# A change to a kernel

A Trainium2 kernel in raw Bass. Each change is traced through the code before it is run; then its result is given, and at the end why.

## The inputs

From the reference program:

~~~python
kernel_name = 'mk_gnn_ffn_d1_gnn_r8_4e9784'
~~~

The reference program's inputs, by name, type and shape:

~~~text
x: float32 [2500, 256]
src: int32 [42500]
dst: int32 [42500]
edge_type_8: int32 [42500]
L0_gnn_W1: float32 [8, 256, 256]
L0_gnn_self_w1: float32 [256, 256]
L0_gnn_b1: float32 [256]
L0_gnn_W2: float32 [8, 256, 256]
L0_gnn_self_w2: float32 [256, 256]
L0_gnn_b2: float32 [256]
L0_ffn_Wr: float32 [256, 8]
L0_ffn_br: float32 [8]
L0_ffn_W1: float32 [8, 256, 512]
L0_ffn_b1: float32 [8, 512]
L0_ffn_W2: float32 [8, 512, 256]
L0_ffn_b2: float32 [8, 256]
L0_ffn_gamma: float32 [256]
L0_ffn_beta: float32 [256]
~~~

## The kernel

This version passes the check below. Parts that the changes do not touch are left out, as marked.

~~~python
from contextlib import ExitStack
import numpy as np
import concourse.bass as bass
from concourse import mybir
F32 = mybir.dt.float32
I32 = mybir.dt.int32
F16 = mybir.dt.float16
U32 = mybir.dt.uint32
ALU = mybir.AluOpType
ACT = mybir.ActivationFunctionType
AX = mybir.AxisListType
DVE_ENGINE = mybir.EngineType.DVE
P = 128
N, D, R, E = 2500, 256, 8, 42500
F, NE = 512, 8
LN_EPS = 1e-5
CAPACITY = float(-(-N * 5 // (4 * NE)))
EC = 128
NCH = -(-E // EC)
CFULL = E // EC
CLAST = E - CFULL * EC
ROWS = -(-NCH // P)
CTAIL = NCH - (ROWS - 1) * P
NEWTON = [1.0, -0.5, 0.0625, -0.5 * 0.0625 ** 3]
RSQRT_N = 10
TAIL_N = 4 + RSQRT_N
TAIL_PARTS = 5 + RSQRT_N
RSQRT_STEPS = 12
TN = 125
NT = N // TN
assert NT * TN == N
WIN = 12
SC = R * WIN
NCOL = N + WIN
GC = 16
NG = NCH // GC
CREST = NCH - NG * GC
AHEAD = 3
LAG = 2
LIN = (3, 16)
GR = 8
SR = 4
NHALF = 2 * NG + 2
PASSES = -(-N // WIN)
GEN_PARTS = [(0, NCH // 2), (NCH // 2, NCH)]
BASE_MAX = NCOL - WIN
MM_CREDIT = 16
ADD_CREDIT = SR
INVALID = 65536.0
RSQRT_MAGIC = float(0x5F3759DF)
KT = D // P
FT = F // P
FH = F // 2
WSCALE = 64.0
FG = 4 * TN
HR = 4
FGROUPS = N // FG
assert FGROUPS * FG == N and FGROUPS % 2 == 1
def ready_chunks(t):
    return GC * (t + LAG)
def slot_uses(slot):
    return (NCH - slot + GR - 1) // GR
def program(nc, x, src, dst, etype, gW, gS, gB, Wr, br, W1, b1, W2, b2, gamma, beta, out):
    lnx = nc.dram_tensor("lnx", [N, D], F32, kind="Internal").ap()
    h1 = nc.dram_tensor("h1", [N, D], F32, kind="Internal").ap()
    table = [lnx, h1]
    ctx = ExitStack()
    with ctx:
        def sb(name, shape, dt=F32):
            return ctx.enter_context(nc.sbuf_tensor(name, shape, dt))
        def sem(name):
            return ctx.enter_context(nc.semaphore(name))
        agg = sb("agg", [P, KT, R, NCOL])
        bulk = sb("bulk", [P, KT * (R + 1) + 3, D])
        W = bulk[:, 0:KT * (R + 1), :]
        hout = bulk[:, KT * (R + 1), :]
        resid = bulk[:, KT * (R + 1) + 1, :]
        selfrow = bulk[:, KT * (R + 1) + 2, :]
        ring = sb("ring", [P, GR * D + SR * SC])
        gath = [ring[:, i * D:(i + 1) * D] for i in range(GR)]
        onehot = [ring[:, GR * D + i * SC:GR * D + (i + 1) * SC] for i in range(SR)]
        edge_i = ring[:, 0:3 * ROWS * P].bitcast(I32).rearrange("p (a j e) -> p a j e", a=3, j=ROWS)
        stage = sb("stage", [P, KT * R, TN])
# ... lines 84 to 86 left out
        xft32 = sb("xft32", [P, KT, TN])
        keyT = sb("keyT", [P, NCH])
        idx = sb("idx", [P, NCH], I32)
        idx_slot = sb("idx_slot", [P, 2 * GR], I32)
        base_row = sb("base_row", [1, ROWS * P], I32)
        ident = sb("ident", [P, P])
# ... lines 93 to 99 left out
        pchunk = [ctx.enter_context(nc.psum_tensor(f"pchunk{i}", [P, 512], F32)) for i in range(SR)]
        plin = ctx.enter_context(nc.psum_tensor("plin", [P, 512], F32))
        ptr = ctx.enter_context(nc.psum_tensor("ptr", [P, 512], F32))
        pxf = ctx.enter_context(nc.psum_tensor("pxf", [P, 512], F32))
        pmisc = ctx.enter_context(nc.psum_tensor("pmisc", [P, 512], F32))
        edges_in = [sem(f"edges_in{a}") for a in range(3)]
        x_in = [sem(f"x_in{i}") for i in range(3)]
        consts = sem("consts")
        consts_v = sem("consts_v")
        edge_clear = sem("edge_clear")
        cleared = sem("cleared")
# ... lines 111 to 126 left out
        idx_ready = sem("idx_ready")
        gathered = [sem(f"gathered{i}") for i in range(GR)]
        onehot_ready = sem("onehot_ready")
        chunk_mm = sem("chunk_mm")
        chunk_add = sem("chunk_add")
        self_in = sem("self_in")
        self_turned = sem("self_turned")
# ... lines 134 to 208 left out
        def x1_view(t, m):
            return agg[0:m, 0, 0:4, bass.ds(TN * t, 64)]
        def xf_view(t, m):
            return agg[0:m, 0, 4:8, bass.ds(TN * t, 64)]
        xfT = [agg[:, 1, h, 0:N].bitcast(F16).rearrange("p (t s n) -> p t s n", s=2, n=TN) for h in range(KT)]
        late = agg[:, 1, KT:R, :].rearrange("p r n -> p (r n)")
        at = 0
        def carve(cols):
            nonlocal at
            at += cols
            assert at <= (R - KT) * NCOL
            return late[:, at - cols:at]
        w1s = carve(2 * KT * F).bitcast(F16).rearrange("p (e s k f) -> p e s k f", e=2, s=2, k=KT)
        w2s = carve(2 * FT * D).bitcast(F16).rearrange("p (e s k d) -> p e s k d", e=2, s=2, k=FT)
        hid = carve(2 * 2 * FT * FG).bitcast(F16).rearrange("p (b k s n) -> p b k s n", b=2, k=2 * FT, s=2)
        flat = bulk[:, :, :].rearrange("p t d -> p (t d)")
        w1e = flat[:, 0:2 * KT * F].rearrange("p (e k f) -> p e k f", e=2, k=KT)
        w2e = flat[:, 2 * KT * F:2 * KT * F + 2 * FT * D].rearrange("p (e k d) -> p e k d", e=2, k=FT)
# ... lines 227 to 233 left out
        ln_stats = ln_cols[:, 0:6 * NT].rearrange("p (t s) -> p t s", s=6)
        ln_mv = ln_cols[:, 6 * NT:8 * NT].rearrange("p (t s) -> p t s", s=2)
        ln_rs = ln_cols[:, 8 * NT:9 * NT]
        ln_var = ln_cols[:, 9 * NT:10 * NT]
        ln_tmp = ln_cols[:, 10 * NT:11 * NT]
        ln_shift = ln_cols[:, 11 * NT:12 * NT]
# ... lines 240 to 242 left out
        def general(eng, L, chunk, windows=()):
            for i, (c0, c1) in enumerate(GEN_PARTS):
                s = len(GEN_PARTS) * L + i
                if i > 0:
                    eng.wait_ge(gen_add[s - 1], PASSES * c0 + 1)
                    for own in windows:
                        eng.wait_ge(own[s - 1], (PASSES + 1) * c0 + 1)
                with eng.Fori(0, c1 - c0) as c:
                    chunk(s, c0, c)
        block = ctx.enter_context(nc.Block())
        def rsqrt_steps(eng, step, y, v, var, tmp):
            yi, vi = y.bitcast(I32), v.bitcast(I32)
            step(eng.tensor_scalar(v, var, LN_EPS, None, ALU.add))
            step(eng.tensor_scalar(yi, vi, 1, None, ALU.arith_shift_right))
            step(eng.tensor_scalar(yi, yi, -1.0, RSQRT_MAGIC, ALU.mult, ALU.add))
            for _ in range(3):
                step(eng.tensor_tensor(tmp, y, y, ALU.mult))
                step(eng.scalar_tensor_tensor(out=tmp, in0=tmp, scalar=-0.5, in1=v, op0=ALU.mult, op1=ALU.mult))
                step(eng.scalar_tensor_tensor(out=y, in0=tmp, scalar=1.5, in1=y, op0=ALU.add, op1=ALU.mult))
# ... lines 262 to 275 left out
        XB = [(0, 7), (7, 14), (14, NT)]
        XACT = 17
        def load_x(eng, b):
            t0, t1 = XB[b]
            eng.dma_start(bulk[0:TN, t0:t1, :],
                          x[t0 * TN:t1 * TN, :].rearrange("(t p) d -> p t d", p=TN)).then_inc(x_in[b], 16)
        @block.sync
        def _(eng):
# ... lines 284 to 300 left out
            for b, (t0, t1) in enumerate(XB):
# ... lines 302 to 304 left out
                eng.dma_start(lnx[t0 * TN:t1 * TN, :].rearrange("(t p) d -> p t d", p=TN),
                              bulk[0:TN, t0:t1, :]).then_inc(lnx_out, 16)
            def load_weights(L):
                eng.dma_start(W[:, 0:KT * R, :], gW[L].rearrange("r (h p) o -> p (r h) o", p=P)).then_inc(w_in, 16)
                eng.dma_start(W[:, KT * R:, :], gS[L].rearrange("(h p) o -> p h o", p=P)).then_inc(w_in, 16)
                eng.dma_start(gbias[:, :], gB[L].rearrange("(a d) -> a d", a=1)).then_inc(w_in, 16)
            def load_rows(L, t, m):
                T = L * NT + t
                eng.wait_ge(self_turned, T + 1)
                eng.dma_start(selfrow[0:m, :], table[L][bass.ds(TN * t, m), :]).then_inc(self_in, 16)
                if L == 1:
                    eng.wait_ge(x1_ready, t + 1)
                    eng.dma_start(resid[0:m, :], x[bass.ds(TN * t, m), :]).then_inc(resid_in, 16)
            def store_h(t, m):
                eng.wait_ge(h_ready, t + 2)
                eng.dma_start(h1[bass.ds(TN * t, m), :], hout[0:m, :]).then_inc(h_out, 16)
# ... lines 321 to 361 left out
        def order_check(eng):
            n = [0]
            def step(ins):
                n[0] += 1
                ins.then_inc(checks, 1)
                eng.wait_ge(checks, n[0])
# ... lines 368 to 372 left out
            step(eng.tensor_scalar(emax, emax, float(WIN - 1), 0.0, ALU.subtract, ALU.max))
            step(eng.tensor_tensor(emax, emax, ebound, ALU.add))
            for j in range(ROWS):
                m = P if j < ROWS - 1 else CTAIL
                ins = eng.tensor_tensor(echk[0:m, j:j + 1], emax[0:m, j:j + 1], eupper[0:m, j:j + 1], ALU.add)
            step(ins)
            for j in range(1, ROWS):
                step(eng.tensor_tensor(echk[:, 0:1], echk[:, 0:1], echk[:, j:j + 1], ALU.add))
            eng.sem_inc(check_ready, 1)
        @block.gpsimd
        def _(eng):
            eng.memset(ident[:, :], 0.0).then_inc(consts, 1)
            eng.iota(pattern_i[:, :], pattern=[[1, R], [R, WIN]], base=0, channel_multiplier=0).then_inc(consts, 1)
            eng.iota(ebound_i[:, :], pattern=[[P, ROWS]], base=-GC * (LAG - 1), channel_multiplier=1).then_inc(consts, 1)
            eng.iota(eupper_i[:, :], pattern=[[P, ROWS]], base=0, channel_multiplier=1).then_inc(consts, 1)
            eng.wait_ge(consts, 1)
# ... lines 389 to 395 left out
            for j in range(ROWS):
                eng.tensor_scalar(edge_f[:, 0, j, :], edge_f[:, 0, j, :], emin[:, j:j + 1], float(R),
                                  ALU.subtract, ALU.mult).then_inc(keys, 1)
            eng.wait_ge(keys, ROWS)
            eng.tensor_tensor(edge_f[:, 1, :, :], edge_f[:, 1, :, :], edge_f[:, 0, :, :],
                              ALU.add).then_inc(rows_ready, 1)
            eng.wait_ge(edges_ready, 1)
            bad = eng.value_load(order_bad, min_val=0, max_val=1)
            with eng.If(bad == 0):
                for L in range(2):
                    def gather(g, j):
                        s = j % GR
                        eng.wait_ge(idx_ready, L * NHALF + 2 * g + j // GR + 1)
                        eng.wait_ge(chunk_mm, MM_CREDIT + L * NCH + GC * g + j - GR + 1)
                        eng.sem_inc(passed, 1)
                        eng.indirect_dma_start(out=gath[s], out_offset=None, in_=table[L][:, :],
                                               in_offset=bass.IndirectOffsetOnAxis(
                                                   ap=idx_slot[:, j:j + 1], axis=0)).then_inc(gathered[s], 16)
                    if L == 0:
                        eng.wait_ge(lnx_out, 48)
                    else:
                        eng.wait_ge(h_out, 16 * NT + 16)
                    with eng.Fori(0, NG) as g:
                        for j in range(GC):
                            gather(g, j)
                    for j in range(CREST):
                        gather(NG, j)
            with eng.Else():
                for L in range(2):
                    if L == 0:
                        eng.wait_ge(lnx_out, 48)
                    else:
                        eng.wait_ge(h_out, 16 * NT + 16)
                    def chunk(s, c0, c):
                        eng.wait_ge(gen_mm[s], PASSES * c + 1)
                        eng.tensor_copy(idx_slot[:, 0:1], idx[:, bass.ds(c0 + c, 1)]).then_inc(gen_idx, 1)
                        eng.wait_ge(gen_idx, L * NCH + c0 + c + 1)
                        eng.sem_inc(passed, 1)
                        eng.indirect_dma_start(out=gath[0], out_offset=None, in_=table[L][:, :],
                                               in_offset=bass.IndirectOffsetOnAxis(
                                                   ap=idx_slot[:, 0:1], axis=0)).then_inc(gen_in, 16)
                    general(eng, L, chunk)
            def add_beta(t, m):
                x1 = x1_view(t, m)
                eng.wait_ge(xf_ready, t + 1)
                eng.sem_inc(passed, 1)
                eng.tensor_tensor(x1, x1, bet[0:m, :].rearrange("p (a b) -> p a b", a=4), ALU.add).then_inc(beta_added, 1)
            eng.wait_ge(beta_in, 16)
            with eng.Fori(0, NT - 1) as t:
                add_beta(t, TN)
            add_beta(NT - 1, TN)
            def lows(q, buf, m):
                for k in range(2 * FT):
                    eng.wait_ge(high_ready, 2 * FT * q + k + 1)
                    eng.tensor_tensor(hid[:, buf, k, 1, 0:m], g32[k % HR][:, 0:m], hid[:, buf, k, 0, 0:m],
                                      ALU.subtract).then_inc(low_ready, 1)
# ... lines 452 to 456 left out
        def _(eng):
            load_x(eng, 0)
            load_x(eng, 1)
            eng.wait_ge(consts_v, 1)
            eng.activation(agg[:, :, :, N:NCOL].rearrange("p h r n -> p (h r) n"),
                           zero.to_broadcast([P, KT * R, WIN]), ACT.Copy)
            eng.activation(agg[:, :, :, 0:AHEAD * TN].rearrange("p h r n -> p (h r) n"),
                           zero.to_broadcast([P, KT * R, AHEAD * TN]), ACT.Copy).then_inc(cleared, 1)
            for b, (t0, t1) in enumerate(XB):
                eng.wait_ge(ln_stat, b + 1)
                for t in range(t0, min(t1, XACT)):
                    m = TN
                    ins = eng.activation(bulk[0:m, t, :], bulk[0:m, t, :], ACT.Identity, bias=ln_shift[0:m, t:t + 1],
                                         scale=ln_rs[0:m, t:t + 1])
                ins.then_inc(ln_ready, 1)
            def turn_self(L, t, m):
                T = L * NT + t
                eng.wait_ge(self_turned, T + 2)
                eng.wait_ge(lin_done, T + 1)
                eng.activation(selfT[:, :, 0:m], ptr[:, 0:KT * m].rearrange("p (k n) -> p k n", k=KT),
                               ACT.Copy).then_inc(selfT_ready, 1)
            def stage_tile(L, t, m):
                T = L * NT + t
                eng.wait_ge(lin_done, T + 1)
                for h in range(KT):
                    eng.activation(stage[:, h * R:(h + 1) * R, 0:m], agg[:, h, :, bass.ds(TN * t, m)],
                                   ACT.Copy).then_inc(staged, 1)
            def relu_rows(t, m):
                eng.wait_ge(lin_done, t + 2)
                eng.wait_ge(h_out, 16 * t + 16)
                eng.activation(hout[0:m, :], plin[0:m, 0:D], ACT.Relu).then_inc(h_ready, 1)
            def keep_xfT(t, m):
                eng.wait_ge(xf_turned, t + 2)
                eng.wait_ge(xfT_ready, t + 1)
                for h in range(KT):
                    eng.activation(xft32[:, h, 0:m], pxf[:, h * TN:h * TN + m], ACT.Identity,
                                   accum_out=colsum[:, h, bass.ds(t, 1)])
                for h in range(KT):
                    ins = eng.activation(xfT[h][:, bass.ds(t, 1), 0, 0:m].rearrange("p a n -> p (a n)"),
                                         pxf[:, h * TN:h * TN + m], ACT.Copy)
                ins.then_inc(xf_high, 1)
            def clear_columns(t, tiles):
                eng.activation(agg[:, :, :, bass.ds(TN * t, TN * tiles)].rearrange("p h r n -> p (h r) n"),
                               zero.to_broadcast([P, KT * R, TN * tiles]), ACT.Copy).then_inc(cleared, 1)
            def copy_indices(L, half, c0, cols):
                eng.wait_ge(chunk_mm, MM_CREDIT + L * NCH + c0 - GR)
                eng.activation(idx_slot[:, half * GR:half * GR + cols], idx[:, bass.ds(c0, cols)],
                               ACT.Copy).then_inc(idx_ready, 1)
            eng.wait_ge(edges_ready, 1)
            bad = eng.value_load(order_bad, min_val=0, max_val=1)
            with eng.If(bad == 0):
                for L in range(2):
                    def group(g, lin=None, end=None, clear=False, copies=(GR, GR), first=False):
                        if lin is not None:
                            turn_self(L, lin, TN)
                            eng.wait_ge(chunk_add, ADD_CREDIT + L * NCH + ready_chunks(lin))
                            stage_tile(L, lin, TN)
                        if copies:
                            copy_indices(L, 0, GC * g + GC, copies[0])
                        if clear:
                            clear_columns(g + AHEAD, 1)
                        if first:
                            clear_columns(0, AHEAD)
                        if L == 1 and end is not None:
                            keep_xfT(end, TN)
                        if L == 0 and lin is not None:
                            relu_rows(lin, TN)
                        if copies:
                            copy_indices(L, 1, GC * g + GC + GR, copies[1])
                    if L == 1:
                        eng.wait_ge(chunk_mm, MM_CREDIT + NCH)
                    copy_indices(L, 0, 0, GR)
                    copy_indices(L, 1, GR, GR)
                    group(0, clear=True)
                    group(1, clear=True)
                    group(2, lin=0, clear=True)
                    with eng.Fori(3, NT - AHEAD) as g:
                        group(g, lin=g - LAG, end=g - LAG - 1, clear=True)
                    for g in range(NT - AHEAD, NG - 1):
                        group(g, lin=g - LAG, end=g - LAG - 1)
                    group(NG - 1, lin=NT - 3, end=NT - 4, copies=(GR, CREST - GR))
                    group(NG, lin=NT - 2, end=NT - 3, copies=None, first=(L == 0))
                    if L == 1:
                        turn_self(L, NT - 1, TN)
                        eng.wait_ge(chunk_add, ADD_CREDIT + L * NCH + NCH)
                        stage_tile(L, NT - 1, TN)
                        keep_xfT(NT - 2, TN)
                        keep_xfT(NT - 1, TN)
                    else:
                        turn_self(L, NT - 1, TN)
                        eng.wait_ge(chunk_add, ADD_CREDIT + L * NCH + NCH)
                        stage_tile(L, NT - 1, TN)
                        relu_rows(NT - 1, TN)
            with eng.Else():
                for L in range(2):
                    eng.wait_ge(gen_add[2 * L + 1], PASSES * (NCH - GEN_PARTS[1][0]) + 1)
                    def tile(t, m):
                        turn_self(L, t, m)
                        stage_tile(L, t, m)
                        if L == 0:
                            relu_rows(t, m)
                        else:
                            keep_xfT(t, m)
                    with eng.Fori(0, NT - 1) as t:
                        tile(t, TN)
                    tile(NT - 1, TN)
            eng.wait_ge(route, ROUTE_LOGITS)
            eng.activation(ex, lg, ACT.Exp, accum_out=rsum).then_inc(route_act, 1)
            eng.wait_ge(route, ROUTE_SCALED)
            eng.activation(ex, lg, ACT.Exp, accum_out=rsum).then_inc(route_act, 1)
            eng.wait_ge(route, ROUTE_DIFF)
            eng.activation(ex[:, 0:2], lg[:, 0:2], ACT.Exp, accum_out=rsum).then_inc(route_act, 1)
            eng.wait_ge(route_act, 3)
            eng.activation(r1, zero[0:1, :, 0], ACT.Gelu).then_inc(route_act, 1)
            for b in range(4):
                e, cols = b // 2, slice(b % 2 * FH, (b % 2 + 1) * FH)
                eng.wait_ge(expert_in[b], 16)
                eng.activation(w1s[:, e, 0, :, cols], w1e[:, e, :, cols], ACT.Copy, scale=WSCALE).then_inc(w1_ready[b], 1)
            eng.wait_ge(b1_ready, 1)
            def gelu(q, buf, m):
                for k in range(2 * FT):
                    eng.wait_ge(up_done, 2 * FT * q + k + 1)
                    eng.wait_ge(low_ready, 2 * FT * q + k + 1)
                    eng.activation(g32[k % HR][:, 0:m], pchunk[k % SR][:, 0:m], ACT.Gelu, bias=b1T[:, k:k + 1],
                                   scale=1.0 / WSCALE).then_inc(gelu_done, 1)
                    eng.wait_ge(gelu_done, SR + 2 * FT * q + k + 1)
                    eng.activation(hid[:, buf, k, 0, 0:m], g32[k % HR][:, 0:m], ACT.Copy).then_inc(high_ready, 1)
# ... lines 584 to 588 left out
        def _(eng):
# ... lines 590 to 592 left out
            for n, (a, j) in enumerate(blocks):
                m = P if j < ROWS - 1 else CTAIL
                if n >= SR:
                    eng.wait_ge(turned_out, n - SR + 1)
# ... lines 597 to 604 left out
            def turn_self(L, t, m):
                T = L * NT + t
                eng.wait_ge(self_in, 16 * T + 16)
                eng.wait_ge(selfT_ready, T + 1)
                for h in range(KT):
                    ins = eng.transpose(ptr[:, h * m:(h + 1) * m], selfrow[0:m, h * P:(h + 1) * P], ident[0:m, 0:m])
                ins.then_inc(self_turned, 1)
            def products(L, t, m, k0, k1):
                T = L * NT + t
                for k in range(k0, k1):
                    if k == 0:
                        if L == 0:
                            eng.wait_ge(h_ready, t + 1)
                        else:
                            eng.wait_ge(h_ready, NT + 1)
                            eng.wait_ge(tail, TAIL_N * t + 1)
                        eng.matmul(plin[0:m, 0:D], ones[0:1, 0:m], gbias[0:1, :], start=True, stop=False)
                    elif k <= KT:
                        if k == 1:
                            eng.wait_ge(selfT_ready, T + 2)
                        eng.matmul(plin[0:m, 0:D], selfT[:, k - 1, 0:m], W[:, KT * R + k - 1, :], start=False, stop=False)
                    else:
                        h, r = (k - KT - 1) // R, (k - KT - 1) % R
                        if r == 0:
                            eng.wait_ge(staged, KT * T + h + 1)
                        ins = eng.matmul(plin[0:m, 0:D], stage[:, h * R + r, 0:m], W[:, KT * r + h, :],
                                         start=False, stop=(k == KT * (R + 1)))
                        if k == KT * (R + 1):
                            ins.then_inc(lin_done, 1)
            STEPS = KT * (R + 1) + 1
            def turn_xf(t, m):
                eng.wait_ge(xf_ready, t + 1)
                eng.wait_ge(xfT_ready, t + 1)
                for h in range(KT):
                    ins = eng.transpose(pxf[:, h * TN:h * TN + m], hout[0:m, h * P:(h + 1) * P], ident[0:m, 0:m])
                ins.then_inc(xf_turned, 1)
            with eng.If(bad == 0):
                for L in range(2):
                    def chunk(g, j):
                        s = j % GR
                        first = j // GR + 1 + L * slot_uses(s)
                        eng.wait_ge(gathered[s], 16 * (2 * g + first))
                        eng.wait_ge(onehot_ready, L * NCH + GC * g + j + 1)
                        eng.wait_ge(chunk_add, L * NCH + GC * g + j + 1)
                        for h in range(KT):
                            ins = eng.matmul(pchunk[j % SR][:, h * SC:(h + 1) * SC], gath[s][:, h * P:(h + 1) * P],
                                             onehot[j % SR], start=True, stop=True)
                        ins.then_inc(chunk_mm, 1)
                    def group(g, chunks, lin=None, end=None):
                        for j in range(chunks):
                            chunk(g, j)
                            if j == 10 and L == 1 and end is not None:
                                turn_xf(end, TN)
                            if lin is None:
                                continue
                            if j == 0:
                                turn_self(L, lin, TN)
                            if j == LIN[0] - 1:
                                products(L, lin, TN, 0, KT + 1)
                            if LIN[0] <= j < LIN[1]:
                                done, left = j - LIN[0], min(chunks, LIN[1]) - LIN[0]
                                products(L, lin, TN, KT + 1 + KT * R * done // left, KT + 1 + KT * R * (done + 1) // left)
                    eng.wait_ge(chunk_add, ADD_CREDIT + L * NCH)
                    group(0, GC)
                    group(1, GC)
                    eng.wait_ge(w_in, 48 * (L + 1))
                    group(2, GC, lin=0)
                    with eng.Fori(3, NG) as g:
                        group(g, GC, lin=g - LAG, end=g - LAG - 1)
                    group(NG, CREST, lin=NT - 2, end=NT - 3)
                    turn_self(L, NT - 1, TN)
                    products(L, NT - 1, TN, 0, STEPS)
                    if L == 1:
                        turn_xf(NT - 2, TN)
                        turn_xf(NT - 1, TN)
            with eng.Else():
                for L in range(2):
                    def chunk(s, c0, c):
                        eng.wait_ge(gen_in, 16 * (L * NCH + c0 + c) + 16)
                        eng.sem_inc(passed_p, 1)
                        with eng.Fori(0, PASSES) as k:
                            eng.wait_ge(gen_hot[s], PASSES * c + k + 1)
                            eng.wait_ge(gen_add[s], PASSES * c + k + 1)
                            for h in range(KT):
                                ins = eng.matmul(pchunk[0][:, h * SC:(h + 1) * SC], gath[0][:, h * P:(h + 1) * P],
                                                 onehot[0], start=True, stop=True)
                            ins.then_inc(gen_mm[s], 1)
                    general(eng, L, chunk)
                    eng.wait_ge(w_in, 48 * (L + 1))
                    def tile(t, m):
                        turn_self(L, t, m)
                        products(L, t, m, 0, STEPS)
                        if L == 1:
                            turn_xf(t, m)
# ... lines 699 to 709 left out
            def up(q, m, first=False):
                for k in range(2 * FT):
                    e, f = k // FT, k % FT
                    if first and f % 2 == 0:
                        eng.wait_ge(w1_ready[k // 2], 2)
                    eng.wait_ge(gelu_done, 2 * FT * q + k + 1)
# ... lines 716 to 723 left out
                    ins.then_inc(up_done, 1)
                    if first and k == 0:
                        eng.wait_ge(b1_in, 32)
                        eng.transpose(ptr[:, 0:2 * FT], b1rows[0:2 * FT, :], ident[0:2 * FT, 0:2 * FT]).then_inc(b1_turned, 1)
            def down(q, buf, tiles):
                for i, mt in enumerate(tiles):
                    eng.wait_ge(y_read, 4 * q + i + 1)
                    for k in range(2 * FT):
                        if i == 0:
                            eng.wait_ge(low_ready, HR + 2 * FT * q + k + 1)
                        for sh, sw in ((0, 0), (0, 1), (1, 0)):
                            ins = eng.matmul(ybank[i][0:mt, 0:D], hid[:, buf, k, sh, i * TN:i * TN + mt],
                                             w2s[:, k // FT, sw, k % FT, :],
                                             start=(k == 0 and sh == 0 and sw == 0),
                                             stop=(k == 2 * FT - 1 and sh == 1))
                    ins.then_inc(down_done, 1)
            eng.wait_ge(xfT_ready, NT + 1)
            up(0, FG, first=True)
            eng.wait_ge(w2_ready, 1)
            with eng.Fori(0, (FGROUPS - 1) // 2) as u:
                up(2 * u + 1, FG)
                down(2 * u, 0, [TN] * 4)
                up(2 * u + 2, FG)
                down(2 * u + 1, 1, [TN] * 4)
            down(FGROUPS - 1, 0, [TN] * 4)
        @block.vector
        def _(eng):
            eng.memset(edge_i[:, 0, ROWS - 1, :], 0)
            eng.memset(edge_i[:, 2, ROWS - 1, :], 0)
            eng.memset(edge_i[:, 1, ROWS - 1, :], int(INVALID)).then_inc(edge_clear, 1)
            eng.memset(small[:, 126:127], 0.0).then_inc(consts_v, 1)
            eng.memset(ones[:, :], 1.0).then_inc(consts_v, 1)
            eng.memset(echk[:, :], 0.0).then_inc(consts_v, 1)
            eng.memset(ln_mv[:, NT - 1, :], 1.0).then_inc(consts_v, 1)
            eng.sem_inc(chunk_mm, MM_CREDIT)
            eng.sem_inc(chunk_add, ADD_CREDIT)
            for s in (self_turned, selfT_ready, lin_done, h_ready, x1_ready, xfT_ready, xf_turned, *gen_mm, *gen_add, *gen_win, *gen_key):
                eng.sem_inc(s, 1)
            for s in (h_out, *o_out):
                eng.sem_inc(s, 16)
            eng.sem_inc(gelu_done, SR)
            eng.sem_inc(y_read, 4)
            eng.sem_inc(tail, TAIL_N)
            eng.sem_inc(low_ready, HR)
            count = [0]
            def step(ins):
                count[0] += 1
                ins.then_inc(pro, 1)
                eng.wait_ge(pro, count[0])
            def bases():
                eng.wait_ge(lists_f, 1)
                eng.tensor_reduce(emin, edge_f[:, 0, :, :], AX.X, ALU.min).then_inc(pro, 1)
                count[0] += 1
                step(eng.tensor_reduce(emax, edge_f[:, 0, :, :], AX.X, ALU.max))
                eng.sem_inc(base_ready, 1)
            eng.wait_ge(consts, 5)
            step(eng.tensor_scalar(ebound_i, ebound_i, GC.bit_length() - 1, None, ALU.arith_shift_right))
            step(eng.tensor_scalar(eupper_i, eupper_i, GC.bit_length() - 1, None, ALU.arith_shift_right))
            step(eng.tensor_scalar(ebound, ebound_i, float(TN), None, ALU.mult))
            step(eng.tensor_scalar(eupper, eupper_i, float(TN), float(AHEAD * TN - WIN), ALU.mult, ALU.add))
            step(eng.tensor_copy(pattern[:, :], pattern_i[:, :]))
            eng.wait_ge(consts_v, 4)
            def rows(t):
                return TN if t < NT - 1 else TN
            def stats_of(t):
                return eng.bn_stats(ln_stats[0:rows(t), t, :], bulk[0:rows(t), t, :])
            def scale(b, meanwhile=()):
                t0, t1 = XB[b]
                rest = list(meanwhile)
                def step_and(ins):
                    count[0] += 1
                    ins.then_inc(pro, 1)
                    if rest:
                        rest.pop(0)()
                    eng.wait_ge(pro, count[0])
                for t in range(t0, t1):
                    ins = eng.bn_aggr(ln_mv[0:rows(t), t, :], ln_stats[0:rows(t), t, :])
                step_and(ins)
                rsqrt_steps(eng, step_and, ln_rs[0:TN, t0:t1], ln_var[0:TN, t0:t1], ln_mv[0:TN, t0:t1, 1],
                            ln_tmp[0:TN, t0:t1])
                assert not rest
                eng.scalar_tensor_tensor(out=ln_shift[0:TN, t0:t1], in0=ln_mv[0:TN, t0:t1, 0], scalar=-1.0,
                                         in1=ln_rs[0:TN, t0:t1], op0=ALU.mult, op1=ALU.mult).then_inc(ln_stat, 1)
            eng.wait_ge(x_in[0], 16)
            for t in range(*XB[0]):
                ins = stats_of(t)
            step(ins)
            for b in range(2):
                eng.wait_ge(x_in[b + 1], 16)
                scale(b, meanwhile=[lambda t=t: stats_of(t).then_inc(ln_stats_in, 1) for t in range(*XB[b + 1])])
                if b == 0:
                    bases()
                eng.wait_ge(ln_stats_in, XB[b + 1][1] - XB[1][0])
            scale(2)
            eng.wait_ge(ln_stat, 3)
            for t in range(XACT, NT):
                ins = eng.tensor_scalar(bulk[0:rows(t), t, :], bulk[0:rows(t), t, :], ln_rs[0:rows(t), t:t + 1],
                                        ln_shift[0:rows(t), t:t + 1], ALU.mult, ALU.add)
            ins.then_inc(ln_ready_v, 1)
            blocks = [(a, j) for a in range(2) for j in range(ROWS)]
            for n, (a, j) in enumerate(blocks):
                m = P if j < ROWS - 1 else CTAIL
                eng.wait_ge(rows_turned, n + 1)
                to = keyT if a == 0 else idx
                ins = eng.tensor_copy(to[:, j * P:j * P + m], pchunk[n % SR][:, 0:m]).then_inc(turned_out, 1)
            eng.wait_ge(rows_turned, len(blocks) + 2)
            step(eng.tensor_copy(base_row[:, :], plin[0:1, 0:ROWS * P]))
            step(eng.tensor_reduce(r1, ptr[0:1, 0:P], AX.X, ALU.max))
            step(eng.tensor_scalar(order_bad, r1, 0.5, None, ALU.is_gt))
            eng.wait_ge(turned_out, len(blocks))
            eng.sem_inc(edges_ready, 1)
            bad = eng.value_load(order_bad, min_val=0, max_val=1)
            def tile_tail(t, m, part):
                def after(k):
                    eng.wait_ge(tail, TAIL_N * (t + 1) + k)
                if part == 0:
                    eng.wait_ge(lin_done, NT + t + 2)
                    eng.wait_ge(resid_in, 16 * t + 16)
                    eng.tensor_tensor(resid[0:m, :], plin[0:m, 0:D], resid[0:m, :], ALU.add).then_inc(tail, 1)
                elif part == 1:
                    after(1)
                    eng.bn_stats(stats[0:m, :], resid[0:m, :]).then_inc(tail, 1)
                elif part == 2:
                    after(2)
                    eng.sem_inc(passed_v, 1)
                    eng.bn_aggr(mv[0:m, :], stats[0:m, :]).then_inc(tail, 1)
                elif part < 3 + RSQRT_N:
                    after(part)
                    rsqrt_step(eng, part - 3, m).then_inc(tail, 1)
                    if part == 3:
                        eng.tensor_copy(x1_view(t, m), resid[0:m, :].rearrange("p (a b) -> p a b", a=4)).then_inc(x1_ready, 1)
                elif part == 3 + RSQRT_N:
# ... lines 856 to 858 left out
                    eng.tensor_scalar(hout[0:m, :].rearrange("p (a b) -> p a b", a=4), x1_view(t, m), mv[0:m, 0:1],
                                      rs[0:m, :], ALU.subtract, ALU.mult).then_inc(tail, 1)
                else:
                    after(part)
                    eng.tensor_copy(xf_view(t, m), hout[0:m, :].rearrange("p (a b) -> p a b", a=4)).then_inc(xf_ready, 1)
            def split_xfT(t, m):
                eng.wait_ge(xf_high, t + 1)
                for h in range(KT):
                    to = xfT[h][:, bass.ds(t, 1), :, 0:m]
                    ins = eng.tensor_tensor(to[:, :, 1, :].rearrange("p a n -> p (a n)"), xft32[:, h, 0:m],
                                            to[:, :, 0, :].rearrange("p a n -> p (a n)"), ALU.subtract)
                ins.then_inc(xfT_ready, 1)
            with eng.If(bad == 0):
                for L in range(2):
                    def one_hot(g, j):
                        eng.tensor_scalar(onehot[j % SR], pattern[:, :], keyT[:, bass.ds(GC * g + j, 1)], None,
                                          ALU.is_equal).then_inc(onehot_ready, 1)
                    def group(g, chunks, clears, end=None):
                        _, base = nc.values_load_multi_w_load_instructions(
                            base_row[0:1, bass.ds(GC * g, GC)], engines=[DVE_ENGINE], min_val=0, max_val=BASE_MAX,
                            skip_runtime_bounds_check_because="a destination node is below N, and a window from there "
                            "ends inside agg")
                        eng.wait_ge(cleared, L * (NT - AHEAD + 1) + clears)
                        part = 0
                        for j in range(chunks):
                            if chunks == GC or j + SR - 1 < chunks:
                                one_hot(g, j + SR - 1)
                            c = L * NCH + GC * g + j
                            eng.wait_ge(chunk_mm, MM_CREDIT + c + 1)
                            eng.wait_ge(chunk_add, ADD_CREDIT + c)
                            to = agg[:, :, :, bass.ds(base[j], WIN)]
                            eng.tensor_tensor(to, to, pchunk[j % SR][:, 0:KT * SC].rearrange(
                                "p (h r n) -> p h r n", h=KT, r=R), ALU.add).then_inc(chunk_add, 1)
                            if L == 1 and end is not None:
                                for _ in range(2):
                                    if part < TAIL_PARTS:
                                        tile_tail(end, TN, part)
                                    part += 1
                                if j == 12:
                                    split_xfT(end, TN)
                    for j in range(SR - 1):
                        one_hot(0, j)
                    group(0, GC, 1)
                    group(1, GC, 2)
                    group(2, GC, 3)
                    with eng.Fori(3, NT - AHEAD) as g:
                        group(g, GC, g + 1, end=g - LAG - 1)
                    for g in range(NT - AHEAD, NG):
                        group(g, GC, NT - AHEAD + 1, end=g - LAG - 1)
                    group(NG, CREST, NT - AHEAD + 1, end=NT - 3)
                    if L == 1:
                        for part in range(TAIL_PARTS):
# ... lines 911 to 915 left out
            with eng.Else():
# ... lines 917 to 921 left out
                for L in range(2):
                    def chunk(s, c0, c):
                        eng.wait_ge(gen_key[s], (PASSES + 1) * c + 1)
                        eng.wait_ge(gen_win[s], (PASSES + 1) * c + 1)
                        eng.sem_inc(passed_v, 1)
                        eng.tensor_copy(key_now, keyT[:, bass.ds(c0 + c, 1)]).then_inc(gen_key[s], 1)
                        eng.tensor_copy(base_now, base_row[0:1, bass.ds(c0 + c, 1)]).then_inc(gen_win[s], 1)
                        with eng.Fori(0, PASSES) as k:
                            n = PASSES * c + k
                            eng.wait_ge(gen_key[s], n + c + 2)
                            eng.wait_ge(gen_win[s], n + c + 2)
                            eng.wait_ge(gen_mm[s], n + 1)
                            eng.sem_inc(passed_v, 1)
                            base = eng.value_load(base_now, min_val=0, max_val=BASE_MAX)
                            eng.tensor_scalar(onehot[0], pattern[:, :], key_now, None,
                                              ALU.is_equal).then_inc(gen_hot[s], 1)
                            eng.wait_ge(gen_mm[s], n + 2)
                            eng.wait_ge(gen_add[s], n + 1)
                            to = agg[:, :, :, bass.ds(base, WIN)]
                            eng.tensor_tensor(to, to, pchunk[0][:, 0:KT * SC].rearrange(
                                "p (h r n) -> p h r n", h=KT, r=R), ALU.add).then_inc(gen_add[s], 1)
                            eng.tensor_scalar(key_now, key_now, float(WIN * R), None,
                                              ALU.subtract).then_inc(gen_key[s], 1)
                            eng.tensor_scalar(base_now, base_now, float(WIN), float(BASE_MAX), ALU.add,
                                              ALU.min).then_inc(gen_win[s], 1)
                    general(eng, L, chunk, windows=(gen_key, gen_win))
                    if L == 0:
                        eng.wait_ge(staged, KT * NT)
                        eng.memset(agg[:, :, :, :], 0.0).then_inc(gen_clear, 1)
                        eng.wait_ge(gen_clear, 2)
                    else:
                        def tile(t, m, last):
                            for part in range(TAIL_PARTS):
                                tile_tail(t, m, part)
                            if not last:
                                split_xfT(t, m)
                        with eng.Fori(0, NT - 1) as t:
# ... lines 959 to 961 left out
            def step(ins):
                n[0] += 1
                ins.then_inc(route, 1)
                eng.wait_ge(route, n[0])
            def mark(want):
                assert n[0] == want, (n[0], want)
            eng.wait_ge(xf_high, NT)
            step(eng.tensor_reduce(sumc, colsum[:, :, :], AX.X, ALU.add))
            mark(ROUTE_SUMS)
            split_xfT(NT - 1, TN)
            eng.wait_ge(ffn_const_in, 48)
            eng.wait_ge(route_pe, 1)
            step(eng.scalar_tensor_tensor(out=lg, in0=pmisc[0:1, 0:NE], scalar=1.0 / N, in1=brow, op0=ALU.mult, op1=ALU.add))
            step(eng.tensor_reduce(r1, lg, AX.X, ALU.max))
            step(eng.tensor_scalar(lg, lg, r1, None, ALU.subtract))
            mark(ROUTE_LOGITS)
            eng.wait_ge(route_act, 1)
            step(eng.reciprocal(r2, rsum))
            step(eng.tensor_scalar(lg, ex, r2, CAPACITY / N, ALU.mult, ALU.min))
            step(eng.tensor_reduce(r1, lg, AX.X, ALU.max))
            step(eng.tensor_scalar(lg, lg, r1, None, ALU.subtract))
# ... lines 983 to 987 left out
            step(eng.reciprocal(r2, rsum))
            step(eng.tensor_scalar(lg[:, 0:2], top[:, 0:2], top[:, 0:1], r2, ALU.subtract, ALU.mult))
            mark(ROUTE_DIFF)
            eng.wait_ge(route_act, 3)
            step(eng.reciprocal(r2, rsum))
            step(eng.tensor_scalar(lg[:, 2:4], ex[:, 0:2], r2, None, ALU.mult))
            mark(ROUTE_WEIGHTS)
            eng.wait_ge(route_pe, 2)
            eng.tensor_scalar(wcol, pmisc[:, 0:2], WSCALE, None, ALU.mult).then_inc(wcol_ready, 1)
            for b in range(4):
                e, cols = b // 2, slice(b % 2 * FH, (b % 2 + 1) * FH)
                eng.wait_ge(w1_ready[b], 1)
                eng.scalar_tensor_tensor(out=w1s[:, e, 1, :, cols], in0=w1e[:, e, :, cols], scalar=WSCALE,
                                         in1=w1s[:, e, 0, :, cols], op0=ALU.mult, op1=ALU.subtract).then_inc(w1_ready[b], 1)
                if b == 1:
                    eng.wait_ge(b1_turned, 1)
# ... lines 1004 to 1006 left out
            for e in range(2):
                step(eng.tensor_scalar(w2s[:, e, 0, :, :], w2e[:, e, :, :], wcol[:, e:e + 1], None, ALU.mult))
                step(eng.scalar_tensor_tensor(out=w2s[:, e, 1, :, :], in0=w2e[:, e, :, :], scalar=wcol[:, e:e + 1],
                                              in1=w2s[:, e, 0, :, :], op0=ALU.mult, op1=ALU.subtract))
            eng.sem_inc(w2_ready, 1)
            step(eng.tensor_scalar(b2w, b2rows[:, 0, :], wcol[:, 0:1], None, ALU.mult))
            step(eng.scalar_tensor_tensor(out=b2w, in0=b2rows[:, 1, :], scalar=wcol[:, 1:2], in1=b2w,
                                          op0=ALU.mult, op1=ALU.add))
            def add_bias(t, m):
                eng.scalar_tensor_tensor(out=xf_view(t, m), in0=b2w[0:m, :].rearrange("p (a b) -> p a b", a=4),
                                         scalar=1.0 / WSCALE, in1=xf_view(t, m), op0=ALU.mult,
                                         op1=ALU.add).then_inc(bias_added, 1)
            with eng.Fori(0, NT - 1) as t:
                add_bias(t, TN)
            add_bias(NT - 1, TN)
            ybank = [plin, ptr, pxf, pmisc]
            def finish(q):
                def z(i):
                    return zrow[i][0:TN, :]
                def in_parts(ap):
                    return ap.rearrange("p (a b) -> p a b", a=4)
                y, v, t = (fin_cols[0:TN, k, :] for k in range(3))
                n = [0]
                def step(ins):
                    n[0] += 1
                    ins.then_inc(fin, 1)
                    eng.wait_ge(fin, FIN_N * q + n[0])
                for i in range(4):
                    eng.wait_ge(down_done, 4 * q + i + 1)
                    eng.wait_ge(o_out[i], 16 * q + 16)
                    eng.scalar_tensor_tensor(out=in_parts(z(i)), in0=in_parts(ybank[i][0:TN, 0:D]),
                                             scalar=1.0 / WSCALE, in1=xf_view(4 * q + i, TN), op0=ALU.mult,
                                             op1=ALU.add).then_inc(y_read, 1)
                    eng.wait_ge(y_read, 4 * q + i + 5)
                    ins = eng.bn_stats(fin_stats[0:TN, i, :], z(i))
# ... lines 1042 to 1051 left out
                for i in range(4):
                    eng.scalar_tensor_tensor(out=in_parts(z(i)), in0=in_parts(z(i)), scalar=y[:, i:i + 1],
                                             in1=x1_view(4 * q + i, TN), op0=ALU.mult, op1=ALU.add).then_inc(o_ready, 1)
                assert n[0] == FIN_N
            FIN_N = 3 + RSQRT_STEPS
# ... lines 1057 to 1060 left out
ROUTE_SUMS = 1
ROUTE_LOGITS = 4
ROUTE_SCALED = 8
ROUTE_TOP = 10
ROUTE_DIFF = 12
ROUTE_WEIGHTS = 14
_INS = ["x", "src", "dst", "edge_type_8", "L0_gnn_W1", "L0_gnn_self_w1", "L0_gnn_b1", "L0_gnn_W2", "L0_gnn_self_w2",
        "L0_gnn_b2", "L0_ffn_Wr", "L0_ffn_br", "L0_ffn_W1", "L0_ffn_b1", "L0_ffn_W2", "L0_ffn_b2", "L0_ffn_gamma",
        "L0_ffn_beta"]
def kernel(**inputs):
# ... lines 1071 to 1074 left out
    for name in _INS:
        a = np.ascontiguousarray(inputs[name])
        arrays["in_" + name] = a
        ap[name] = nc.dram_tensor("in_" + name, a.shape, mybir.dt.from_np(a.dtype), kind="ExternalInput").ap()
    out = nc.dram_tensor("out_rows", (N, D), F32, kind="ExternalOutput").ap()
# ... lines 1080 to 1086 left out
~~~

## The check

Each version is built for the chip and then run in the instruction-level simulator with its race detector on. The run must end, and the outputs must be finite and agree with the reference within bounds. A version can fail by a data race, a semaphore race, a deadlock, NaN or inf, wrong values, a read of memory that it has not written, or a refusal by the build. The simulator fills memory that was never written with NaN and refuses most reads of bytes that still belong to an earlier tile. The race detector takes semaphore waits and drains, with what follows from them, as order. Queue order serves between TensorE's matmuls and transposes, except in the row-tile case below; on another engine it does not order a compute instruction's write after an earlier compute instruction's read, whatever the distance. It also counts as data races, when nothing orders them, two engines on one PSUM bank and 32-partition quadrant, reads included; two matmuls from different row tiles of one tiling mode into one bank and quadrant; and two Pool instructions in which different Q7 cores both read or both write the same 16 partitions, the cores being counted from each operand's start partition. A wait on an engine's compute instruction covers its earlier compute instructions. Most reads of SBUF or PSUM bytes last written under another tensor's name are refused, padding included.

## Change 1, to the kernel above

~~~diff
--- before.py
+++ after.py
@@ -519,10 +519,10 @@
                             clear_columns(0, AHEAD)
                         if L == 1 and end is not None:
                             keep_xfT(end, TN)
+                        if copies:
+                            copy_indices(L, 1, GC * g + GC + GR, copies[1])
                         if L == 0 and lin is not None:
                             relu_rows(lin, TN)
-                        if copies:
-                            copy_indices(L, 1, GC * g + GC + GR, copies[1])
                     if L == 1:
                         eng.wait_ge(chunk_mm, MM_CREDIT + NCH)
                     copy_indices(L, 0, 0, GR)
@@ -653,7 +653,7 @@
                     def group(g, chunks, lin=None, end=None):
                         for j in range(chunks):
                             chunk(g, j)
-                            if j == 10 and L == 1 and end is not None:
+                            if j == 13 and L == 1 and end is not None:
                                 turn_xf(end, TN)
                             if lin is None:
                                 continue
~~~

### Trace

1. The diff, hunk by hunk.
 - ACT `group`: `copy_indices(L, 1, ...)` now precedes `relu_rows(lin, TN)`. It touches idx_slot columns 8 to 15, hout, plin, and the semaphores idx_ready, chunk_mm, lin_done, h_out and h_ready. `keep_xfT` still precedes both.
 - PE `group`: `turn_xf(end, TN)` is issued at `j == 13` instead of `j == 10` when L is 1. It touches pxf, hout, ident, xf_ready, xfT_ready and xf_turned.

2. Constants. E = 42500 and EC = 128 give CFULL = 332 with 4 edges over, so NCH = 333. NG = 333 // 16 = 20 and CREST = 13. NT = 2500 / 125 = 20. TAIL_PARTS = 15.

3. Hunk 1, layer 0. Can moving the copy ahead of the relu stall anything? At g = 5 the copy waits for `MM_CREDIT + L * NCH + c0 - GR` with c0 = 104, that is 96 finished chunks, all of groups 0 to 5. On PE the final product of tile 3 (`k == KT * (R + 1)`) comes at j = 15, after `chunk(g, 15)`; it has no wait of its own, and the `staged` waits of the tile's earlier products are already given by `stage_tile` earlier in ACT's group. The relu then waits `lin_done >= t + 2`. The PE chunks up to 15 need no h_ready from this tile: product k = 0 waits `h_ready, t + 1`, the relu of the previous tile. No cycle arises.

4. Does the earlier copy overwrite indices still being read? Its wait is unchanged and needs the matmuls of chunks through 16g + 15. Each of those waited on `gathered[s]`, so the gathers reading the old indices had completed. The count of idx_ready per group stays at two in the same half order. Group 20 has `copies=None`, so only its relu remains. Hunk 1 is closed by `eng.wait_ge(chunk_mm, ...)`.

5. Hunk 2, a middle trip, L = 1, g = 10, end = 7. DVE issues two tail parts per j, so part 14, the xf_ready increment, falls at j = 7. At j = 12 DVE runs `split_xfT(7)`, which waits `xf_high >= 8`. Xf_high comes from ACT's `keep_xfT(7)`, which needs `xf_turned >= 9`, now raised after PE's chunk 13. Can PE reach chunk 13 while DVE sits at j = 12?

6. PE chunk 13 needs chunk_add of `L * NCH + 16g + 14`; with the credit of 4 that is the adds through chunk 9 of the group, already issued. Its one-hot (`one_hot(g, j + SR - 1)`) was issued at j = 10. Its gather needs the matmul of chunk 5 and an index copy made in the preceding ACT group. Then `turn_xf(7)` finds xf_ready 8 and xfT_ready 8 (one initial plus splits 0 to 6). ACT's earlier work in the group, including the copy waiting for 16g + 8 chunks, does not depend on DVE's later adds. Middle trips move on.

7. Last trip: `group(NG, CREST, lin=NT - 2, end=NT - 3)` runs `for j in range(chunks)` with chunks = 13, so j goes 0 to 12. Is `j == 13` ever true? No; j = 10 would have been. Thus `turn_xf(17, TN)` is never emitted. After the group PE emits only `turn_xf(NT - 2)` and `turn_xf(NT - 1)`, tiles 18 and 19.

8. Consequences, in values. xf_turned begins at 1 and gains 17 from tiles 0 to 16 (g = 3 to 19), reaching 18. ACT in group 20 executes `keep_xfT(17)`, waiting `xf_turned, t + 2` = 19. DVE at j = 12 waits `xf_high >= 18`, while it holds 17.

9. Can the later transposes supply the missing 19? PE first runs `turn_self(L, 19)` and `products(L, 19, ...)`. Product k = 1 waits `selfT_ready, T + 2` for tile 19, whose ACT `turn_self` stands behind the blocked keep_xfT. Even past that, `turn_xf(18)` waits `xf_ready >= 19`, needing DVE's tail of tile 18, behind the blocked split, and `xfT_ready >= 19`, needing split 17 itself. ACT, DVE and PE therefore wait in a ring.

10. Path taken: this lies under `bad == 0`. The `Else` branch has its own unconditional `turn_xf(t, m)` and would escape. The drawn edges and part of `order_check` are not printed. A mean of 17 edges per node makes a 128-edge chunk of sorted destinations span about 8 or 9 nodes, within WIN = 12, which favours the fast path.

11. Weighing: hunk 1 holds and middle trips of hunk 2 hold. On the fast path the missing transpose of tile 17 blocks every schedule at the end of layer 1, before the expert stage and any output. No earlier race was found. The forecast is a hang; only destinations rejected by the order test would avoid it.

Verdict before the run: it deadlocks (chance of passing: 4 in 100).

### Result

The version deadlocked.

~~~text
DeadlockException: Deadlock detected!
simulate(): machine quiescent with 42 timeline(s) still parked — deadlock:
  core 0 I-1370: parked on SemWait { wait: SyncWait { sync_type: semaphore, id: 149, ant_name: Some("xf_turned"), wait_mode: sem_ge_imm, wait_value: Some(19), wait_reg: None }, receive_overhead_ns: 4 }
  core 0 I-145: parked on SemWait { wait: SyncWait { sync_type: semaphore, id: 146, ant_name: Some("x1_ready"), wait_mode: sem_ge_imm, wait_value: Some(20), wait_reg: None }, receive_overhead_ns: 0 }
  core 0 I-2867: parked on SemWait { wait: SyncWait { sync_type: semaphore, id: 147, ant_name: Some("tail"), wait_mode: sem_ge_imm, wait_value: Some(267), wait_reg: None }, receive_overhead_ns: 29 }
[cut]
~~~

## Trying a fix

Step 7 found it: `j == 13` never occurs with `CREST` = 13. `xf_turned` 19 is `keep_xfT(17)`; `tail` 267 = 14 * 19 + 1 fits `products` for tile 19, `x1_ready` 20 its `load_rows`. The message is cut. The repair tried here transposes tile 17 inside group 20.

~~~diff
--- before.py
+++ after.py
@@ -654,5 +654,5 @@
                         for j in range(chunks):
                             chunk(g, j)
-                            if j == 13 and L == 1 and end is not None:
+                            if j == min(13, chunks - 1) and L == 1 and end is not None:
                                 turn_xf(end, TN)
                             if lin is None:
~~~

Full groups keep position 13; group 20 now transposes tile 17 after chunk 12, raising `xf_turned` to 19. Chunk 12 needs adds only through chunk 8, and tail part 14 falls at j = 7, so both precede the split that waits on `xf_high`. Every tile is transposed once, and no space is added. The remaining risk is a race in left-out lines or one hidden by the hang. Chance of passing: 95 in 100.

The patched version passed the check.

The run confirms that the transpose of tile 17 was missing and that nothing further fails with it back; the patched version was not run on a chip. It is a cure: `turn_xf` has work again in group 20, with no wait added. It gives up only index 13 there, using 12. Hunk 1 was not tested alone. DVE's `if j == 12:` would lose its split if CREST fell below 13.

## Why change 1 failed

The deciding rule comes from the code: a wait whose only remaining increments, here PE's `turn_xf(NT - 2)` and `turn_xf(NT - 1)`, stand behind that same wait never ends. Before the change, index 10 lay below the 13 chunks of the last group. A chip would hang as well, since the Trainium skill's page on debugging hangs names unsatisfiable semaphore waits as a cause (not run).

The trace in hindsight. The forecast of a hang was right. Step 7 decided it, and the counts of step 8 hold when recomputed.

Step 9 names PE's k = 1 wait, but PE meets an earlier one at k = 0, `eng.wait_ge(tail, TAIL_N * t + 1)`, so the ring closes one product sooner. The conclusion is unchanged.

Step 10 leaned on unprinted edges and on sorted destinations. The hang settles that doubt, since the `Else` path transposes each tile. Steps 3 and 4, which cleared the moved copy, fit the pass of the patched version, which keeps that copy where the change put it.

To carry over. When work is pinned to one index of an unrolled loop and that index moves, check it against the shortest trip count among the calls that must do the work, then recount the semaphore that the work raises at its last consumer.
